# A change to a kernel

A Trainium2 kernel in raw Bass. Each change is traced through the code before it is run; then its result is given, and at the end why.

## The reference

~~~python
import numpy as np
import jax
import jax.numpy as jnp
def _softmax(x, axis=-1):
    return jax.nn.softmax(x, axis=axis)
def _gelu(x):
    return jax.nn.gelu(x, approximate=True)
def _silu(x):
    return jax.nn.silu(x)
def _sigmoid(x):
    return jax.nn.sigmoid(x)
def _layernorm(x, axis=-1, eps=1e-05):
    m = jnp.mean(x, axis=axis, keepdims=True)
    v = jnp.var(x, axis=axis, keepdims=True)
    return (x - m) / jnp.sqrt(v + eps)
def _scatter_add(tgt, idx, src, axis=0):
    return tgt.at[idx].add(src)
def _segment_sum(src, seg, n):
    return jax.ops.segment_sum(src, seg, n)
kernel_name = 'mk_seq_postln_d1_jaxref_r4_f37549'
def setup_inputs(seed: int=0):
    np.random.seed(seed)
    _w = jnp.asarray
    def _L0_attn_setup():
        import jax, jax.numpy as jnp
        import numpy as np
        B, T, H, DK, DV = (4, 512, 256, 256, 256)
        key = jax.random.key(seed)
        ks = jax.random.split(key, 9)
        s = lambda fan_in: 1.0 / np.sqrt(fan_in)
        return {'y_all': jax.random.normal(ks[0], (B, T, H), dtype=jnp.float32), 'Wq': jax.random.uniform(ks[1], (H, DK), jnp.float32, -s(H), s(H)), 'bq': jax.random.uniform(ks[2], (DK,), jnp.float32, -s(H), s(H)), 'Wk': jax.random.uniform(ks[3], (H, DK), jnp.float32, -s(H), s(H)), 'bk': jax.random.uniform(ks[4], (DK,), jnp.float32, -s(H), s(H)), 'Wv': jax.random.uniform(ks[5], (H, DV), jnp.float32, -s(H), s(H)), 'bv': jax.random.uniform(ks[6], (DV,), jnp.float32, -s(H), s(H)), 'Wo': jax.random.uniform(ks[7], (DV, H), jnp.float32, -s(DV), s(DV)), 'bo': jax.random.uniform(ks[8], (H,), jnp.float32, -s(DV), s(DV))}
    _L0_attn_in = _L0_attn_setup()
    def _L0_ffn_setup():
        import jax, jax.numpy as jnp
        import numpy as np
        BLOCK = 16
        _GRID = jnp.array([0.0, 0.5, 1.0, 1.5, 2.0, 3.0, 4.0, 6.0], dtype=jnp.float32)
        _MID = jnp.array([0.25, 0.75, 1.25, 1.75, 2.5, 3.5, 5.0], dtype=jnp.float32)
        def fp4_quant_dequant(x):
            shape = x.shape
            xb = x.reshape(shape[:-1] + (shape[-1] // BLOCK, BLOCK))
            scale = jnp.max(jnp.abs(xb), axis=-1, keepdims=True) / 6.0
            scale = jnp.maximum(scale, jnp.float32(1e-12))
            xn = xb / scale
            idx = jnp.searchsorted(_MID, jnp.abs(xn))
            q = _GRID[idx] * jnp.sign(xn) * scale
            return q.reshape(shape)
        def fp4_linear(x, w):
            xq = fp4_quant_dequant(x)
            wq = fp4_quant_dequant(w)
            return jnp.einsum('bsk,nk->bsn', xq, wq)
        key = jax.random.key(seed)
        k1, k2, k3, k4 = jax.random.split(key, 4)
        H, I = (256, 704)
        x = jax.random.normal(k1, (4, 1024, H), dtype=jnp.float32)
        w_gate = jax.random.normal(k2, (I, H), dtype=jnp.float32) * 0.02
        w_up = jax.random.normal(k3, (I, H), dtype=jnp.float32) * 0.02
        w_down = jax.random.normal(k4, (H, I), dtype=jnp.float32) * 0.02
        return {'x': x, 'w_gate': w_gate, 'w_up': w_up, 'w_down': w_down}
    _L0_ffn_in = _L0_ffn_setup()
    _d = {'L0_attn_y_all': _L0_attn_in['y_all'], 'L0_attn_Wq': _L0_attn_in['Wq'], 'L0_attn_bq': _L0_attn_in['bq'], 'L0_attn_Wk': _L0_attn_in['Wk'], 'L0_attn_bk': _L0_attn_in['bk'], 'L0_attn_Wv': _L0_attn_in['Wv'], 'L0_attn_bv': _L0_attn_in['bv'], 'L0_attn_Wo': _L0_attn_in['Wo'], 'L0_attn_bo': _L0_attn_in['bo'], 'L0_ffn_w_gate': _L0_ffn_in['w_gate'], 'L0_ffn_w_up': _L0_ffn_in['w_up'], 'L0_ffn_w_down': _L0_ffn_in['w_down']}
    _x0 = _d['L0_attn_y_all']
    _d['L0_attn_y_all'] = jax.random.normal(jax.random.fold_in(jax.random.key(seed), 1), (8, 2048, 256), dtype=_x0.dtype)
    del _x0
    return _d
def reference(L0_attn_y_all, L0_attn_Wq, L0_attn_bq, L0_attn_Wk, L0_attn_bk, L0_attn_Wv, L0_attn_bv, L0_attn_Wo, L0_attn_bo, L0_ffn_w_gate, L0_ffn_w_up, L0_ffn_w_down):
    def _L0_attn_ref(y_all, Wq, bq, Wk, bk, Wv, bv, Wo, bo):
        import jax, jax.numpy as jnp
        import numpy as np
        B, T, H, DK, DV = (4, 512, 256, 256, 256)
        dk = Wq.shape[1]
        q = (y_all @ Wq + bq) / jnp.sqrt(jnp.asarray(dk, y_all.dtype))
        k = y_all @ Wk + bk
        v = y_all @ Wv + bv
        scores = jnp.einsum('bqd,bkd->bqk', q, k)
        t = y_all.shape[1]
        causal = jnp.tril(jnp.ones((t, t), dtype=bool))
        scores = jnp.where(causal[None], scores, jnp.asarray(-jnp.inf, scores.dtype))
        w = jax.nn.softmax(scores, axis=-1)
        ctx = jnp.einsum('bqk,bkd->bqd', w, v)
        return ctx @ Wo + bo
    def _L0_ffn_ref(x, w_gate, w_up, w_down):
        import jax, jax.numpy as jnp
        import numpy as np
        BLOCK = 16
        _GRID = jnp.array([0.0, 0.5, 1.0, 1.5, 2.0, 3.0, 4.0, 6.0], dtype=jnp.float32)
        _MID = jnp.array([0.25, 0.75, 1.25, 1.75, 2.5, 3.5, 5.0], dtype=jnp.float32)
        def fp4_quant_dequant(x):
            shape = x.shape
            xb = x.reshape(shape[:-1] + (shape[-1] // BLOCK, BLOCK))
            scale = jnp.max(jnp.abs(xb), axis=-1, keepdims=True) / 6.0
            scale = jnp.maximum(scale, jnp.float32(1e-12))
            xn = xb / scale
            idx = jnp.searchsorted(_MID, jnp.abs(xn))
            q = _GRID[idx] * jnp.sign(xn) * scale
            return q.reshape(shape)
        def fp4_linear(x, w):
            xq = fp4_quant_dequant(x)
            wq = fp4_quant_dequant(w)
            return jnp.einsum('bsk,nk->bsn', xq, wq)
        gate = fp4_linear(x, w_gate)
        y = fp4_linear(x, w_up)
        h = jax.nn.silu(gate) * y
        return fp4_linear(h, w_down)
    x = L0_attn_y_all
    x = _layernorm(x + _L0_attn_ref(x, L0_attn_Wq, L0_attn_bq, L0_attn_Wk, L0_attn_bk, L0_attn_Wv, L0_attn_bv, L0_attn_Wo, L0_attn_bo), axis=-1)
    x = _layernorm(x + _L0_ffn_ref(x, L0_ffn_w_gate, L0_ffn_w_up, L0_ffn_w_down), axis=-1)
    return x
_drawn_inputs = setup_inputs
def setup_inputs(seed=0):
    import zlib
    import numpy as np
    out = dict(_drawn_inputs(seed))
    spreads = {}
    factors = {'L0_attn_Wq': 5.852,
     'L0_attn_bq': 8.0,
     'L0_attn_Wk': 5.786,
     'L0_attn_bk': 64.0,
     'L0_attn_bv': 2.707}
    for name, (base, spread) in spreads.items():
        noise = np.random.default_rng([zlib.crc32(name.encode()), seed]).standard_normal(out[name].shape)
        drawn = base * np.exp(spread * noise) if base else spread * noise
        out[name] = jnp.asarray(drawn.astype(out[name].dtype))
    for name, factor in factors.items():
        out[name] = (out[name] * factor).astype(out[name].dtype)
    return out
~~~

## The kernel

This version passes the check below. Parts that the changes do not touch are left out, as marked.

~~~python
import concourse.bass as bass
from concourse import mybir
from contextlib import ExitStack
F32 = mybir.dt.float32
F32R = mybir.dt.float32r
BF16 = mybir.dt.bfloat16
U32 = mybir.dt.uint32
ALU = mybir.AluOpType
ACT = mybir.ActivationFunctionType
AX = mybir.AxisListType
P = 128
BATCH, SEQ, H, INNER = 8, 2048, 256, 704
KH = H // P
TILES = SEQ // P
CHUNK = 4
ROWS = CHUNK * P
CHUNKS = TILES // CHUNK
BLOCK = 16
HALF = INNER // 2
# ... lines 20 to 25 stand in the diff
NUDGE = 1.0 + 2.0 ** -22
MAGIC = 1.5 * 2.0 ** 22
# ... lines 28 to 30 left out
FFN_TILES = 2 * INNER // P
def groups(i):
    return i // CHUNK + 1
# ... lines 34 to 40 stand in the diff
SETUP_BANKS = 4
GROUPS_BEFORE = [sum(groups(j) for j in range(i)) for i in range(TILES + 1)]
def program(nc, y, Wq, bq, Wk, bk, Wv, bv, Wo, bo, wg, wu, wd, out):
    ctx = ExitStack()
    with ctx:
        def sb(name, shape, dt=F32):
            return ctx.enter_context(nc.sbuf_tensor(name, shape, dt))
# ... lines 48 to 81 stand in the diff
        neg_max = sb("neg_max", [P, 1])
        exp_bias = sb("exp_bias", [P, 2])
# ... lines 84 to 89 left out
        hamax, hinv = (sb(n, [P, INNER // BLOCK]) for n in ("hamax", "hinv"))
        xscale, hscale = sb("xscale", [P, 2, H // BLOCK]), sb("hscale", [P, 2, INNER // BLOCK])
        psS = ctx.enter_context(nc.psum_tensor("psS", [P, CHUNKS * ROWS], F32))
        psA = ctx.enter_context(nc.psum_tensor("psA", [P, ROWS], F32))
        psB = ctx.enter_context(nc.psum_tensor("psB", [P, ROWS], F32))
        psC = ctx.enter_context(nc.psum_tensor("psC", [P, ROWS], F32))
        psO = ctx.enter_context(nc.psum_tensor("psO", [P, ROWS], F32))
        w_loaded = sem("w_loaded")
        ffn_loaded = sem("ffn_loaded")
        consts_set = sem("consts_set")
        prep = sem("prep")
        prep_pe = sem("prep_pe")
# ... lines 102 to 109 left out
        v_done = sem("v_done")
        turned_y = sem("turned_y")
        turned_x = sem("turned_x")
# ... lines 113 to 116 left out
        exp_done = sem("exp_done")
        pT_hi_set = sem("pT_hi_set")
        proj_hi_set = sem("proj_hi_set")
        v_hi_set = sem("v_hi_set")
        yT_hi_set = sem("yT_hi_set")
        xT_hi_set = sem("xT_hi_set")
        hT_hi_set = sem("hT_hi_set")
        silu_done = sem("silu_done")
# ... lines 125 to 127 left out
        pT_lo_set = sem("pT_lo_set")
        proj_lo_set = sem("proj_lo_set")
        v_lo_set = sem("v_lo_set")
        yT_lo_set = sem("yT_lo_set")
        xT_lo_set = sem("xT_lo_set")
# ... lines 133 to 139 left out
        h_scale = sem("h_scale")
        h_abs = sem("h_abs")
        h_magic = sem("h_magic")
        ln2 = sem("ln2")
# ... lines 144 to 150 stand in the diff
        x_quant = sem("x_quant")
        h_quant = sem("h_quant")
# ... lines 153 to 157 left out
        raw_qT, raw_kT, raw_vT = raw_q, raw_k, raw_v
        raw_bvb = raw[:, 2048:2048 + KH * P]
        raw_bkb = raw[:, 2304:2304 + KH * P]
        raw_bo = raw[0:1, 2560:2560 + H]
        raw_ones = raw[0:1, 2816:2816 + P]
        raw_bv, raw_bk, raw_bq = raw[:, 2944:2944 + KH], raw[:, 2946:2946 + KH], raw[:, 2948:2948 + KH]
        FW = FFN_TILES * H
# ... lines 165 to 171 stand in the diff
        w_banks = []
        for k in range(KH):
            for c in range(-(-FFN_TILES // CHUNK)):
                lo, hi = c * CHUNK, min((c + 1) * CHUNK, FFN_TILES)
# ... lines 176 to 185 left out
        value_bank, x_bank = score_bank(2), score_bank(3)
# ... lines 187 to 194 left out
        def blocks(ap, n=BLOCK):
            return ap.rearrange("p (b k) -> p b k", k=n)
# ... lines 197 to 200 left out
        def after_tile(it, t, each=1, more=0):
            return it * (TILES * each) + (t * each + more)
        def after_group(it, t, g):
            on, i = turns(t)
            return it * GROUPS_BEFORE[TILES] + (on * GROUPS_BEFORE[TILES] + GROUPS_BEFORE[i] + g)
        def after_piece(it, c, more):
            return it * (KH * CHUNKS) + (KH * c + more)
        def wait(eng, semaphore, value):
            if not (isinstance(value, int) and value <= 0):
                eng.wait_ge(semaphore, value)
# ... lines 211 to 214 left out
        def exists(tile, end):
            return tile >= 0 and (end is None or tile < end)
        def chunk_work(t, end=None):
# ... lines 218 to 234 stand in the diff
            return it * (16 * CHUNKS // 2) + 16 * (t // CHUNK // 2 + 1)
        def piece_dst(piece, q):
            c, m = piece
# ... lines 238 to 243 left out
        def _(sp):
# ... lines 245 to 277 left out
            for n in range(2):
                sp.wait_ge(y_loaded[n], 16 * (BATCH * CHUNKS // 2))
        @block.gpsimd
        def _(pool):
            pool.memset(ident[:, :], 0.0).then_inc(consts_set, 1)
# ... lines 283 to 302 stand in the diff
            pool.tensor_tensor(up, up, up_magic, ALU.add).then_inc(up_quant, 1)
            pool.wait_ge(up_quant, 2)
# ... lines 305 to 317 stand in the diff
                pool.tensor_tensor(yb[:, t % 2, :], y_in[:, t % (2 * CHUNK), :], vbias[:, :], ALU.add).then_inc(yb_set, 1)
            def quant_div(done, it, t, out, src, inv, n, scale, each, at):
                wait(pool, scale, after_tile(it, t, each, at))
                pool.tensor_tensor(blocks(out), blocks(src), spread(inv, n), ALU.mult).then_inc(done, 1)
# ... lines 322 to 330 left out
            def step(it, t, end=None):
                def has(lag):
                    return exists(t - lag, end)
                if has(4):
                    quant_div(h_quant, it, t - 4, hv, h, hinv[:, :], INNER // BLOCK, h_scale, 4, 4)
                if has(2):
                    quant_div(x_quant, it, t - 2, xv[:, :], nx1[:, (t - 2) % 6, :], xinv[:, :], H // BLOCK,
# ... lines 338 to 345 stand in the diff
                    wait(pool, h_quant, after_tile(it, t - 4, 4, 2))
                    pool.tensor_tensor(hp.bitcast(F32), hv, hp.bitcast(F32), ALU.subtract).then_inc(h_quant, 1)
                    h_times_scale(it, t - 4)
                if has(2):
                    wait(pool, x_magic, after_tile(it, t - 2, more=1))
# ... lines 351 to 365 left out
        def _(act):
            def copy_work(it, kind, which):
                if kind == "pair":
                    wait(act, turned_y, work_counted(it, kind, which))
                    act.activation(yT_hi[:, :, pair_cols(which)], psC[:, :].rearrange("p (k n) -> p k n", k=KH),
                                   ACT.Copy).then_inc(yT_hi_set, 1)
                else:
# ... lines 373 to 386 stand in the diff
            def step(it, t, end=None):
                def has(lag):
                    return exists(t - lag, end)
                on, i = turns(t)
# ... lines 391 to 402 left out
                def silu(a):
                    wait(act, gate_done, after_tile(it, t - 3, 2, a + 1))
                    wait(act, h_done, after_tile(it, t - 4, 2, a + 1))
                    act.activation(gate[:, a * HALF:(a + 1) * HALF], gate_bank(a)[:, 0:HALF],
                                   ACT.Silu).then_inc(silu_done, 1)
# ... lines 408 to 420 stand in the diff
                    act.activation(probs[:, t % 2, 0:(i + 1) * P], psS[:, 0:(i + 1) * P], ACT.Exp,
# ... lines 422 to 439 stand in the diff
                    act.activation(c2[:, t % 2, :], nz2[:, :], ACT.Identity, scale=-1.0, bias=mv2[:, 0:1]).then_inc(c2_set, 1)
                if has(7):
                    wait(act, rstd_set, t - 1)
                    wait(act, c2_set, after_tile(it, t - 7, more=1))
# ... lines 444 to 456 stand in the diff
                                   bias=mv1[:, 0:1]).then_inc(nx1_set, 1)
                if has(3):
# ... lines 459 to 465 left out
        def _(dve):
            count = [0]
            def link(ins):
                count[0] += 1
                ins.then_inc(prep, 1)
                dve.wait_ge(prep, count[0])
            def split(hi, lo, src):
                link(dve.tensor_copy(hi, src))
                link(dve.tensor_tensor(lo, src, hi.bitcast(F32), ALU.subtract))
            def w_scales(w, n, sixth=SIXTH):
                link(dve.tensor_reduce(wamax[:, n, :], blocks(w), AX.X, ALU.max, apply_absolute_value=True))
                link(dve.tensor_scalar(wscale[:, n, :], wamax[:, n, :], sixth, 6e-12 * sixth, ALU.mult, ALU.max))
# ... lines 478 to 501 stand in the diff
            link(dve.tensor_copy(raw_kT, psS[:, ROWS:ROWS + KH * H]))
            link(dve.tensor_copy(raw_vT, psS[:, 2 * ROWS:2 * ROWS + KH * H]))
# ... lines 504 to 509 left out
            w_magics(first, 0)
            assert count[0] == PREP_FIRST_M
# ... lines 512 to 523 stand in the diff
                    wait(dve, yT_hi_set, work_counted(it, kind, which))
                    dve.tensor_tensor(yT_lo[:, :, pair_cols(which)], psC[:, :].rearrange("p (k n) -> p k n", k=KH),
                                      yT_hi[:, :, pair_cols(which)].bitcast(F32), ALU.subtract).then_inc(yT_lo_set, 1)
                else:
                    wait(dve, proj_hi_set, work_counted(it, kind, which))
                    dve.scalar_tensor_tensor(out=piece_dst(which, qT_lo), in0=psC[:, :],
                                             scalar=qbias[:, which[1]:which[1] + 1],
                                             in1=piece_dst(which, qT_hi).bitcast(F32), op0=ALU.add,
                                             op1=ALU.subtract).then_inc(proj_lo_set, 1)
# ... lines 533 to 553 left out
            def step(it, t, end=None):
                def has(lag):
                    return exists(t - lag, end)
# ... lines 557 to 585 left out
                if has(4):
                    gated(t - 4, 1)
                    h_max(t - 4, 1)
                    wait(dve, h_scale, after_tile(it, t - 4, 4, 2))
# ... lines 590 to 603 stand in the diff
                    if has(4):
                        magics(h_magic, h_abs, t - 4, hp)
                if has(0):
                    for c in range(groups(i)):
                        wait(dve, scores_done, after_group(it, t, c + 1))
                        lo, hi = c * ROWS, min((c + 1) * ROWS, (i + 1) * P)
# ... lines 610 to 615 left out
                if has(6):
                    wait(dve, ln2, after_tile(it, t - 6, 3, 1))
                    dve.bn_stats(st2[:, :], nz2[:, :]).then_inc(ln2, 1)
                if has(0):
                    wait(dve, max_merged, after_tile(it, t, more=1))
                    wait(dve, row_shift_set, after_tile(it, t, more=1))
                    shift = row_shift[:, t % 2:t % 2 + 1]
# ... lines 623 to 654 stand in the diff
                    dve.reciprocal(row_inv[:, :], row_sum[:, (t - 1) % 2:(t - 1) % 2 + 1]).then_inc(ln1, 1)
                    wait(dve, pv_group, after_group(it, t, 0))
                    wait(dve, yb_set, after_tile(it, t - 1, more=1))
                    wait(dve, nx1_set, after_tile(it, t - 2, more=1))
# ... lines 659 to 671 left out
                if has(1) or has(6):
                    if has(1):
                        wait(dve, ln1, after_tile(it, t - 1, 4, 4))
                    if has(6):
# ... lines 676 to 683 stand in the diff
                    wait(dve, nx1_set, after_tile(it, t - 1, more=1))
                    block_max(x_scale, nx1[:, (t - 1) % 6, :], xamax[:, :])
# ... lines 686 to 702 left out
        def _(pe):
            def three(dst, a_hi, a_lo, b_hi, b_lo, first, last):
                pe.matmul(dst, a_hi, b_hi, start=first, stop=False)
# ... lines 706 to 712 stand in the diff
                        mm = pe.transpose(psS[:, n * ROWS + m * H + k * P:n * ROWS + m * H + (k + 1) * P],
                                          raw_w[:, k * H + m * P:k * H + (m + 1) * P], ident[:, :])
            mm.then_inc(prep_pe, 1)
            pe.wait_ge(prep, PREP_TURNED)
            def product(dst, a, b, extra=None):
                for k in range(KH):
                    mm = pe.matmul(dst, a(k), b(k), start=(k == 0), stop=(k == KH - 1 and extra is None))
                if extra is not None:
                    mm = pe.matmul(dst, *extra, start=False, stop=True)
                return mm
            def rows_of(w, k):
                return w[:, k * H:(k + 1) * H]
            def block_of(w, k, m):
                return w[:, k * H + m * P:k * H + (m + 1) * P]
            def spread_of(b, k):
                return b[:, k * P:(k + 1) * P]
            for m in range(KH):
                product(psS[:, m * H:(m + 1) * H], lambda k: block_of(raw_qT, k, m), lambda k: rows_of(raw_kT, k))
                product(psS[:, ROWS + m * H:ROWS + (m + 1) * H], lambda k: block_of(raw_vT, k, m),
                        lambda k: rows_of(raw_o, k))
                product(psS[:, 3 * ROWS + m:3 * ROWS + m + 1], lambda k: block_of(raw_kT, k, m),
                        lambda k: raw_bq[:, k:k + 1])
            product(psS[:, 3 * ROWS + KH:3 * ROWS + KH + 1], lambda k: spread_of(raw_bkb, k),
# ... lines 736 to 743 stand in the diff
                    for k in range(KH):
                        for j in range(2):
                            mm = pe.transpose(psC[:, (2 * k + j) * P:(2 * k + j + 1) * P],
                                              y_in[:, which % 4 * 2 + j, k * P:(k + 1) * P], ident[:, :])
                    mm.then_inc(turned_y, 1)
# ... lines 749 to 755 stand in the diff
                    mm.then_inc(proj_done, 1)
            pe.wait_ge(prep, PREP_ATTN)
            for n, work in enumerate(first_work):
# ... lines 759 to 784 left out
            def step(it, t, end=None):
                def has(lag):
                    return exists(t - lag, end)
                on, i = turns(t)
                tp = t - 1
                n = groups(turns(tp)[1]) if has(1) else 0
                ip = turns(tp)[1]
                def scores():
                    wait(pe, proj_lo_set, after_piece(it, t // CHUNK, KH))
# ... lines 794 to 808 stand in the diff
                def turn_p(g, freed):
                    if g < n:
                        if g == 0:
                            wait(pe, exp_done, after_tile(it, tp, more=1))
                        wait(pe, *freed)
                        for j in range(g * CHUNK, min((g + 1) * CHUNK, ip + 1)):
                            mm = pe.transpose(psAB(g)[:, (j % CHUNK) * P:(j % CHUNK + 1) * P],
                                              probs[:, tp % 2, j * P:(j + 1) * P], ident[:, :])
                        mm.then_inc(turned_p, 1)
                def with_v(g):
                    if 0 <= g < n:
                        wait(pe, pT_lo_set, after_group(it, tp, g + 1))
                        if g == 0:
                            wait(pe, v_lo_set, after_tile(it, tp, more=1))
                            if has(6):
                                wait(pe, ln2, after_tile(it, t - 6, 3, 1))
                            else:
                                wait(pe, ln1, after_tile(it, t - 2, 4, 2))
                        slot = (GROUPS_BEFORE[ip] + g) % 2
# ... lines 828 to 834 stand in the diff
                    for j in range(KD):
                        mm = pe.transpose(ps[:, j * P:(j + 1) * P],
                                          hq[:, (t - 5) % 2, a, j * P:(j + 1) * P], ident[:, :])
                    mm.then_inc(turned_h, 1)
                def half(dst, col):
                    for k in range(KH):
                        ks = slice(k * P, (k + 1) * P)
                        mm = three(dst[:, 0:HALF], xT_hi[:, ks], xT_lo[:, ks],
                                   wgu_hi[:, k, col:col + HALF], wgu_lo[:, k, col:col + HALF], k == 0, k == KH - 1)
                    return mm
# ... lines 845 to 905 stand in the diff
                        wait(pe, exp_done, after_tile(it, t, more=1))
                    half(gate_bank(0), 0).then_inc(gate_done, 1)
# ... lines 908 to 945 left out
~~~

## The check

Each version is built for the chip and then run in the instruction-level simulator with its race detector on. The run must end, and the outputs must be finite and agree with the reference within bounds. A version can fail by a data race, a semaphore race, a deadlock, NaN or inf, wrong values, a read of memory that it has not written, or a refusal by the build. The simulator fills memory that was never written with NaN and refuses most reads of bytes that still belong to an earlier tile.

## Change 1, to the kernel above

~~~diff
--- before.py
+++ after.py
@@ -20,6 +20,9 @@
 KD = 3
 HPAD = KD * P
 LAG = 7
+RING = CHUNKS + 1
+V_SLOTS = TILES + 1
+V_COLS = H + 2
 QSCALE = 1.0 / 16.0
 EPS = 1e-5
 SIXTH = 1.0 / 6.0
@@ -34,7 +37,7 @@
 PREP_TURNED = 8
 PREP_SCALES = PREP_TURNED + 4
 PREP_FIRST_M = PREP_SCALES + 7
-PREP_ATTN = PREP_FIRST_M + 8
+PREP_ATTN = PREP_FIRST_M + 9
 PREP_SECOND_M = PREP_ATTN + 2
 PREP_GU = PREP_SECOND_M + 3
 PREP_D = PREP_GU + 10
@@ -48,34 +51,32 @@
         def sem(name):
             return ctx.enter_context(nc.semaphore(name))
         wqk_hi, wqk_lo = sb("wqk_hi", [P, KH, H], F32R), sb("wqk_lo", [P, KH, H], F32R)
-        wvo_hi, wvo_lo = sb("wvo_hi", [P, KH, H], F32R), sb("wvo_lo", [P, KH, H], F32R)
+        wvo_hi, wvo_lo = sb("wvo_hi", [P, KH, V_COLS], F32R), sb("wvo_lo", [P, KH, V_COLS], F32R)
         wgu_hi, wgu_lo = sb("wgu_hi", [P, KH, 2 * INNER], F32R), sb("wgu_lo", [P, KH, 2 * INNER], F32R)
         wd_hi, wd_lo = sb("wd_hi", [P, 2 * KD, H], F32R), sb("wd_lo", [P, 2 * KD, H], F32R)
         qbias = sb("qbias", [P, KH])
-        shift_w = sb("shift_w", [P, H])
         shift_b = sb("shift_b", [P, 1])
         vbias = sb("vbias", [P, H])
         ident, ident_bf = sb("ident", [P, P]), sb("ident_bf", [P, P], BF16)
         mask = sb("mask", [P, P], BF16)
         minus_half = sb("minus_half", [P, 2])
         y_in = sb("y_in", [P, 2 * CHUNK, H])
-        yT_hi, yT_lo = sb("yT_hi", [P, KH, SEQ], F32R), sb("yT_lo", [P, KH, SEQ], F32R)
-        y_shift = sb("y_shift", [P, H])
+        yT_hi, yT_lo = sb("yT_hi", [P, KH, RING * ROWS], F32R), sb("yT_lo", [P, KH, RING * ROWS], F32R)
         qT_hi, qT_lo = sb("qT_hi", [P, 2, KH, ROWS], F32R), sb("qT_lo", [P, 2, KH, ROWS], F32R)
-        v_hi, v_lo = sb("v_hi", [P, TILES, H], F32R), sb("v_lo", [P, TILES, H], F32R)
+        v_hi, v_lo = sb("v_hi", [P, V_SLOTS, H], F32R), sb("v_lo", [P, V_SLOTS, H], F32R)
         pT_hi, pT_lo = sb("pT_hi", [P, 2, ROWS], F32R), sb("pT_lo", [P, 2, ROWS], F32R)
         probs = sb("probs", [P, 2, SEQ])
-        yb = sb("yb", [P, 2, H])
+        late = sb("late", [P, 6, H])
+        yb, xq, c2 = late[:, 0:2, :], late[:, 2:4, :], late[:, 4:6, :]
         z1, nx1 = sb("z1", [P, H]), sb("nx1", [P, 6, H])
         xv, xp = sb("xv", [P, H]), sb("xp", [P, H], F32R)
-        xq = sb("xq", [P, 2, H])
         xT_hi, xT_lo = sb("xT_hi", [P, H], F32R), sb("xT_lo", [P, H], F32R)
         ffn = sb("ffn", [P, 4, INNER])
         gate, h, hv = (ffn[:, n, :] for n in range(3))
         hp = ffn[:, 3, :].bitcast(F32R)
         hq = sb("hq", [P, 2, 2, HPAD])
         hT_hi, hT_lo = sb("hT_hi", [P, 2, HPAD], F32R), sb("hT_lo", [P, 2, HPAD], F32R)
-        nz2, c2, x2 = sb("nz2", [P, H]), sb("c2", [P, 2, H]), sb("x2", [P, 2, H])
+        nz2, x2 = sb("nz2", [P, H]), sb("x2", [P, 2, H])
         chunk_max = sb("chunk_max", [P, CHUNKS])
         table_probe = sb("table_probe", [P, 1])
         row_shift = sb("row_shift", [P, 2])
@@ -144,7 +145,6 @@
         c2_set = sem("c2_set")
         x2_done = sem("x2_done")
         yb_set = sem("yb_set")
-        y_shift_set = sem("y_shift_set")
         row_shift_set = sem("row_shift_set")
         var_set = sem("var_set")
         rstd_set = sem("rstd_set")
@@ -165,7 +165,8 @@
         DW = KH * INNER
         raw_gu = ffn[:, :, :].rearrange("p a n -> p (a n)")
         raw_d = nx1[:, :, :].rearrange("p a n -> p (a n)")[:, 0:DW]
-        w_magic = sb("w_magic", [P, 2, DW])
+        w_magic = (hq[:, :, :, :].rearrange("p s a n -> p (s a n)")[:, 0:DW],
+                   late[:, :, :].rearrange("p a n -> p (a n)")[:, 0:DW])
         wamax, wscale, wdiv, winv = (sb(n, [P, 2, DW // BLOCK]) for n in ("wamax", "wscale", "wdiv", "winv"))
         def setup_bank(n):
             return psS[:, (n % SETUP_BANKS) * ROWS:(n % SETUP_BANKS + 1) * ROWS]
@@ -218,17 +219,16 @@
             c, r = t // CHUNK + 1, t % CHUNK
             if not exists(c * CHUNK, end):
                 return []
-            work = [("pair", 2 * c), ("pair", 2 * c + 1), ("piece", (c, 0)), ("piece", (c, 1))]
-            if c % CHUNKS:
-                return [work[r]]
-            return work if r == CHUNK - 1 else []
+            return [[("pair", 2 * c), ("pair", 2 * c + 1), ("piece", (c, 0)), ("piece", (c, 1))][r]]
         def work_counted(it, kind, which):
             return after_pair(it, which) if kind == "pair" else after_piece(it, which[0], which[1] + 1)
         def work_split(kind):
             return yT_lo_set if kind == "pair" else proj_lo_set
         def pair_cols(pair):
-            n = pair % (TILES // 2)
-            return slice(n * 2 * P, (n + 1) * 2 * P)
+            c, n = divmod(pair, CHUNK // 2)
+            return slice(c % RING * ROWS + n * 2 * P, c % RING * ROWS + (n + 1) * 2 * P)
+        def chunk_cols(c, lo=0, hi=ROWS):
+            return slice(c % RING * ROWS + lo, c % RING * ROWS + hi)
         def after_pair(it, pair):
             return it * (TILES // 2) + pair + 1
         def y_landed(it, t):
@@ -283,20 +283,21 @@
             pool.memset(ident_bf[:, :], 0.0).then_inc(consts_set, 1)
             pool.memset(mask[:, :], 0.0).then_inc(consts_set, 1)
             pool.memset(minus_half[:, :], -0.5).then_inc(consts_set, 1)
-            pool.memset(hq[:, :, :, :], 0.0).then_inc(consts_set, 1)
             pool.memset(raw_ones, 1.0).then_inc(consts_set, 1)
             pool.memset(moments[:, :, :], 1.0).then_inc(consts_set, 1)
             for slot in range(2):
                 pool.memset(x2[:, slot, :], 0.0).then_inc(stored[slot], 16)
+            for w in (wvo_hi, wvo_lo):
+                pool.memset(w[:, :, H + 1:H + 2].bitcast(F32), 0.0).then_inc(consts_set, 1)
             pool.memset(wd_hi[:, :, :].bitcast(F32), 0.0).then_inc(consts_set, 1)
             pool.memset(wd_lo[:, :, :].bitcast(F32), 0.0).then_inc(consts_set, 1)
-            pool.wait_ge(consts_set, 9)
+            pool.wait_ge(consts_set, 10)
             for m in (ident, ident_bf):
                 pool.affine_select(out=m[:, :], in_=m[:, :], compare_op=ALU.not_equal, fill=1.0,
                                    base=0, pattern=[[-1, P]], channel_multiplier=1).then_inc(consts_set, 1)
             pool.affine_select(out=mask[:, :], in_=mask[:, :], compare_op=ALU.is_ge, fill=NEG,
                                base=0, pattern=[[-1, P]], channel_multiplier=1).then_inc(consts_set, 1)
-            up, up_magic = raw_gu[:, DW:FW], w_magic[:, 1, :]
+            up, up_magic = raw_gu[:, DW:FW], w_magic[1]
             pool.wait_ge(prep, PREP_SCALES)
             pool.tensor_tensor(blocks(up), blocks(up), spread(winv[:, 1, :], DW // BLOCK), ALU.mult).then_inc(up_quant, 1)
             pool.wait_ge(prep, PREP_SECOND_M)
@@ -305,13 +306,8 @@
             pool.tensor_tensor(up, up, up_magic, ALU.subtract).then_inc(up_quant, 1)
             pool.wait_ge(up_quant, 3)
             pool.tensor_tensor(blocks(up), blocks(up), spread(wscale[:, 1, :], DW // BLOCK), ALU.mult).then_inc(up_quant, 1)
-            def shift_product(it, t):
+            def residual(it, t):
                 wait(pool, y_loaded[(t // CHUNK) % 2], y_landed(it, t))
-                wait(pool, row_shift_set, after_tile(it, t))
-                pool.tensor_tensor(y_shift[:, :], y_in[:, t % (2 * CHUNK), :], shift_w[:, :],
-                                   ALU.mult).then_inc(y_shift_set, 1)
-            shift_product(0, 0)
-            def residual(it, t):
                 if t % CHUNK == CHUNK - 1:
                     wait(pool, turned_y, after_pair(it, 2 * (t // CHUNK) + 1))
                 wait(pool, ln1, after_tile(it, t - 2, 4, 2))
@@ -338,8 +334,6 @@
                               x_scale, 4, 3)
                 if has(0):
                     residual(it, t)
-                if has(-1):
-                    shift_product(it, t + 1)
                 if has(4):
                     wait(pool, h_magic, after_tile(it, t - 4, more=1))
                     pool.tensor_tensor(hv, hv, hp.bitcast(F32), ALU.add).then_inc(h_quant, 1)
@@ -373,14 +367,9 @@
                     wait(act, proj_done, work_counted(it, kind, which))
                     act.activation(piece_dst(which, qT_hi), psC[:, :], ACT.Identity,
                                    bias=qbias[:, which[1]:which[1] + 1]).then_inc(proj_hi_set, 1)
-            def sum_shift(it, t):
-                wait(act, y_shift_set, after_tile(it, t, more=1))
-                act.activation(y_shift[:, :], y_shift[:, :], ACT.Identity, bias=shift_b[:, :],
-                               accum_out=row_shift[:, t % 2:t % 2 + 1]).then_inc(row_shift_set, 1)
             act.wait_ge(prep, PREP_ATTN)
             for work in first_work:
                 copy_work(0, *work)
-            sum_shift(0, 0)
             for n, (bank, hi, _) in enumerate(w_banks):
                 act.wait_ge(prep_pe, 3 + n)
                 act.activation(hi, bank, ACT.Copy).then_inc(w_hi_set, 1)
@@ -408,13 +397,19 @@
                 def size_of(quant, tile, dst, src, done):
                     wait(act, quant, after_tile(it, tile, 4, 1))
                     act.activation(dst, src, ACT.Abs, scale=SPREAD).then_inc(done, 1)
+                if has(3):
+                    wait(act, turned_x, after_tile(it, t - 3, more=1))
+                    act.activation(xT_hi[:, :], x_bank[:, 0:H], ACT.Copy).then_inc(xT_hi_set, 1)
+                if has(0):
+                    wait(act, v_done, after_tile(it, t, more=1))
+                    act.activation(row_shift[:, t % 2:t % 2 + 1], value_bank[:, H:H + 1], ACT.Identity,
+                                   bias=shift_b[:, :]).then_inc(row_shift_set, 1)
+                    act.activation(v_hi[:, t % V_SLOTS, :], value_bank[:, 0:H], ACT.Copy).then_inc(v_hi_set, 1)
                 copy_p(0)
                 copy_p(1)
                 if has(4):
                     size_of(h_quant, t - 4, hp.bitcast(F32), hv, h_abs)
                 work = chunk_work(t, end)
-                if len(work) > 1:
-                    copy_work(it, *work[0])
                 if has(0):
                     wait(act, max_done, after_tile(it, t, more=1))
                     wait(act, turned_p, after_group(it, t - 1, 0))
@@ -422,18 +417,10 @@
                                    bias=exp_bias[:, t % 2:t % 2 + 1],
                                    accum_out=row_sum[:, t % 2:t % 2 + 1]).then_inc(exp_done, 1)
                 copy_p(2)
-                if len(work) > 1:
-                    copy_work(it, *work[1])
                 copy_p(3)
-                if has(0):
-                    wait(act, v_done, after_tile(it, t, more=1))
-                    act.activation(v_hi[:, i, :], value_bank[:, 0:H], ACT.Copy).then_inc(v_hi_set, 1)
-                if has(3):
-                    wait(act, turned_x, after_tile(it, t - 3, more=1))
-                    act.activation(xT_hi[:, :], x_bank[:, 0:H], ACT.Copy).then_inc(xT_hi_set, 1)
                 if has(2):
                     size_of(x_quant, t - 2, xp[:, :].bitcast(F32), xv[:, :], x_abs)
-                for item in work[0:1] if len(work) == 1 else work[2:3]:
+                for item in work:
                     copy_work(it, *item)
                 if has(6):
                     wait(act, ln2, after_tile(it, t - 6, 3, 3))
@@ -444,13 +431,9 @@
                     wait(act, stored[(t - 7) % 2], 16 * ((t - 7) // 2 + 1))
                     act.activation(x2[:, (t - 7) % 2, :], c2[:, (t - 7) % 2, :], ACT.Identity,
                                    scale=rstd2(t - 7)).then_inc(x2_done, 1)
-                if has(-1):
-                    sum_shift(it, t + 1)
                 if has(5):
                     copy_h(0)
                     copy_h(1)
-                if len(work) > 3:
-                    copy_work(it, *work[3])
                 if has(1):
                     wait(act, ln1, after_tile(it, t - 1, 4, 4))
                     act.activation(nx1[:, (t - 1) % 6, :], z1[:, :], ACT.Identity, scale=-1.0,
@@ -478,24 +461,24 @@
                 link(dve.tensor_scalar(wdiv[:, n, :], wamax[:, n, :], SIXTH * NUDGE, 1e-12 * NUDGE, ALU.mult, ALU.max))
                 link(dve.reciprocal(winv[:, n, :], wdiv[:, n, :]))
             def w_magics(w, n):
-                m = w_magic[:, n, :]
+                m = w_magic[n]
                 link(dve.tensor_scalar(m.bitcast(U32), w.bitcast(U32), EXPONENT, None, ALU.bitwise_and))
                 link(dve.tensor_scalar(m, m, MAGIC, MAGIC, ALU.mult, ALU.max))
             def w_div(w, n):
                 link(dve.tensor_tensor(blocks(w), blocks(w), spread(winv[:, n, :], DW // BLOCK), ALU.mult))
             def w_add(w, n):
-                link(dve.tensor_tensor(w, w, w_magic[:, n, :], ALU.add))
+                link(dve.tensor_tensor(w, w, w_magic[n], ALU.add))
             def w_subtract(w, n):
-                link(dve.tensor_tensor(w, w, w_magic[:, n, :], ALU.subtract))
+                link(dve.tensor_tensor(w, w, w_magic[n], ALU.subtract))
             def w_times_scale(w, n):
                 link(dve.tensor_tensor(blocks(w), blocks(w), spread(wscale[:, n, :], DW // BLOCK), ALU.mult))
             first, second, down = raw_gu[:, 0:DW], raw_gu[:, DW:FW], raw_d
             dve.wait_ge(w_loaded, 16 * 8)
             link(dve.tensor_scalar(raw_bq, raw_bq, QSCALE, None, ALU.mult))
-            dve.wait_ge(consts_set, 9)
+            dve.wait_ge(consts_set, 10)
             for k in range(KH):
                 for spread_b, b in ((raw_bvb, raw_bv), (raw_bkb, raw_bk)):
-                    link(dve.tensor_scalar(spread_b[:, k * P:(k + 1) * P], hq[:, 0, 0, 0:P], b[:, k:k + 1], None,
+                    link(dve.tensor_scalar(spread_b[:, k * P:(k + 1) * P], x2[:, 0, 0:P], b[:, k:k + 1], None,
                                            ALU.add))
             dve.wait_ge(prep_pe, 1)
             link(dve.tensor_scalar(raw_qT, psS[:, 0:KH * H], QSCALE, None, ALU.mult))
@@ -512,12 +495,12 @@
             dve.wait_ge(prep_pe, 2)
             split(wqk_hi[:, :, :].rearrange("p k n -> p (k n)"), wqk_lo[:, :, :].rearrange("p k n -> p (k n)"),
                   psS[:, 0:KH * H])
-            split(wvo_hi[:, :, :].rearrange("p k n -> p (k n)"), wvo_lo[:, :, :].rearrange("p k n -> p (k n)"),
-                  psS[:, ROWS:ROWS + KH * H])
+            split(wvo_hi[:, :, 0:H], wvo_lo[:, :, 0:H], blocks(psS[:, ROWS:ROWS + KH * H], H))
+            split(wvo_hi[:, :, H:H + 1], wvo_lo[:, :, H:H + 1],
+                  blocks(psS[:, 3 * ROWS + KH + 1:3 * ROWS + 2 * KH + 1], 1))
             link(dve.tensor_copy(vbias[:, :], psS[:, 2 * ROWS:2 * ROWS + H]))
-            link(dve.tensor_copy(shift_w[:, :], psS[:, 2 * ROWS + H:3 * ROWS]))
             link(dve.tensor_copy(qbias[:, :], psS[:, 3 * ROWS:3 * ROWS + KH]))
-            link(dve.tensor_scalar(shift_b[:, :], psS[:, 3 * ROWS + KH:3 * ROWS + KH + 1], 1.0 / H, None, ALU.mult))
+            link(dve.tensor_copy(shift_b[:, :], psS[:, 3 * ROWS + KH:3 * ROWS + KH + 1]))
             assert count[0] == PREP_ATTN
             def rest_of_work(it, kind, which):
                 if kind == "pair":
@@ -590,14 +573,22 @@
                     wait(dve, h_quant, after_tile(it, t - 6, 4, 4))
                     dve.tensor_scalar(hscale[:, t % 2, :], hamax[:, :], SIXTH * NUDGE, 1e-12 * NUDGE,
                                       ALU.mult, ALU.max).then_inc(h_scale, 1)
+                if has(4):
+                    wait(dve, h_scale, after_tile(it, t - 4, 4, 3))
+                    dve.reciprocal(hinv[:, :], hscale[:, t % 2, :]).then_inc(h_scale, 1)
+                if has(3):
+                    wait(dve, xT_hi_set, after_tile(it, t - 3, more=1))
+                    dve.tensor_tensor(xT_lo[:, :], x_bank[:, 0:H], xT_hi[:, :].bitcast(F32),
+                                      ALU.subtract).then_inc(xT_lo_set, 1)
+                if has(0):
+                    wait(dve, v_hi_set, after_tile(it, t, more=1))
+                    dve.tensor_tensor(v_lo[:, t % V_SLOTS, :], value_bank[:, 0:H], v_hi[:, t % V_SLOTS, :].bitcast(F32),
+                                      ALU.subtract).then_inc(v_lo_set, 1)
                 if has(6):
                     wait(dve, c2_set, after_tile(it, t - 7, more=1))
                     wait(dve, down_done, after_tile(it, t - 6, more=1))
                     dve.scalar_tensor_tensor(out=nz2[:, :], in0=nx1[:, (t - 6) % 6, :], scalar=rstd1(t - 6),
                                              in1=psO[:, 0:H], op0=ALU.mult, op1=ALU.subtract).then_inc(ln2, 1)
-                if has(4):
-                    wait(dve, h_scale, after_tile(it, t - 4, 4, 3))
-                    dve.reciprocal(hinv[:, :], hscale[:, t % 2, :]).then_inc(h_scale, 1)
                 rest_of_p(0)
                 rest_of_p(1)
                 def h_magics():
@@ -623,32 +614,16 @@
                     dve.tensor_scalar(exp_bias[:, t % 2:t % 2 + 1], neg_max[:, :], shift, shift,
                                       ALU.subtract, ALU.add).then_inc(max_done, 1)
                 work = chunk_work(t, end)
-                def rest_of_v():
-                    if has(0):
-                        wait(dve, v_hi_set, after_tile(it, t, more=1))
-                        dve.tensor_tensor(v_lo[:, i, :], value_bank[:, 0:H], v_hi[:, i, :].bitcast(F32),
-                                          ALU.subtract).then_inc(v_lo_set, 1)
-                def rest_of_x():
-                    if has(3):
-                        wait(dve, xT_hi_set, after_tile(it, t - 3, more=1))
-                        dve.tensor_tensor(xT_lo[:, :], x_bank[:, 0:H], xT_hi[:, :].bitcast(F32),
-                                          ALU.subtract).then_inc(xT_lo_set, 1)
                 if not (has(0) and groups(i) > 1):
                     h_magics()
-                if len(work) > 1:
-                    rest_of_work(it, *work[0])
                 if has(6):
                     wait(dve, ln2, after_tile(it, t - 6, 3, 2))
                     dve.bn_aggr(mv2, st2[:, :]).then_inc(ln2, 1)
                 rest_of_p(2)
-                if len(work) > 1:
-                    rest_of_work(it, *work[1])
                 rest_of_p(3)
-                rest_of_v()
-                rest_of_x()
                 if has(2):
                     magics(x_magic, x_abs, t - 2, xp[:, :])
-                for item in work[0:1] if len(work) == 1 else work[2:3]:
+                for item in work:
                     rest_of_work(it, *item)
                 if has(1):
                     wait(dve, exp_done, after_tile(it, t - 1, more=1))
@@ -676,8 +651,6 @@
                         wait(dve, ln2, after_tile(it, t - 6, 3, 3))
                     wait(dve, rstd_set, t - 1)
                     dve.tensor_scalar(ve[:, :], moments[:, :, 1], EPS, None, ALU.add).then_inc(var_set, 1)
-                if len(work) > 3:
-                    rest_of_work(it, *work[3])
                 if has(3):
                     gated(t - 3, 0)
                 if has(1):
@@ -706,7 +679,7 @@
                 pe.matmul(dst, a_hi, b_lo, start=False, stop=False)
                 return pe.matmul(dst, a_lo, b_hi, start=False, stop=last)
             pe.wait_ge(w_loaded, 16 * 8)
-            pe.wait_ge(consts_set, 12)
+            pe.wait_ge(consts_set, 13)
             for n, raw_w in enumerate((raw_q, raw_k, raw_v)):
                 for k in range(KH):
                     for m in range(KH):
@@ -736,8 +709,10 @@
                     lambda k: raw_bq[:, k:k + 1])
             product(psS[:, 2 * ROWS:2 * ROWS + H], lambda k: spread_of(raw_bvb, k), lambda k: rows_of(raw_o, k),
                     (raw_ones, raw_bo))
-            product(psS[:, 2 * ROWS + H:3 * ROWS], lambda k: spread_of(raw_bkb, k),
-                    lambda k: rows_of(raw_qT, k)).then_inc(prep_pe, 1)
+            for m in range(KH):
+                mm = product(psS[:, 3 * ROWS + KH + 1 + m:3 * ROWS + KH + 2 + m], lambda k: block_of(raw_qT, k, m),
+                             lambda k: raw_bk[:, k:k + 1])
+            mm.then_inc(prep_pe, 1)
             def do_work(it, kind, which):
                 if kind == "pair":
                     wait(pe, y_loaded[(which // 2) % 2], y_landed(it, 2 * which))
@@ -749,7 +724,7 @@
                 else:
                     c, m = which
                     wait(pe, yT_lo_set, after_pair(it, 2 * c + 1))
-                    cols = slice(c % CHUNKS * ROWS, (c % CHUNKS + 1) * ROWS)
+                    cols = chunk_cols(c)
                     for k in range(KH):
                         mm = three(psC[:, :], wqk_hi[:, k, m * P:(m + 1) * P], wqk_lo[:, k, m * P:(m + 1) * P],
                                    yT_hi[:, k, cols], yT_lo[:, k, cols], k == 0, k == KH - 1)
@@ -794,15 +769,20 @@
                     q = slice((i % CHUNK) * P, (i % CHUNK + 1) * P)
                     par = (t // CHUNK) % 2
                     for c in range(groups(i)):
-                        if has(4):
+                        if c == 2:
+                            wait(pe, v_lo_set, after_tile(it, t, more=1))
+                        elif c == 3:
+                            wait(pe, xT_lo_set, after_tile(it, t - 3, more=1))
+                        elif has(4):
                             wait(pe, h_done if c % 2 else silu_done, after_tile(it, t - 4, 2, c // 2 + 1))
                         elif c == 0:
                             wait(pe, exp_done, after_tile(it, t - 1, more=1))
                         lo, hi = c * ROWS, min((c + 1) * ROWS, (i + 1) * P)
+                        keys = chunk_cols(on * CHUNKS + c, 0, hi - lo)
                         diagonal = c == groups(i) - 1
                         for k in range(KH):
                             mm = three(psS[:, lo:hi], qT_hi[:, par, k, q], qT_lo[:, par, k, q],
-                                       yT_hi[:, k, lo:hi], yT_lo[:, k, lo:hi], k == 0, k == KH - 1 and not diagonal)
+                                       yT_hi[:, k, keys], yT_lo[:, k, keys], k == 0, k == KH - 1 and not diagonal)
                         if diagonal:
                             mm = pe.matmul(psS[:, hi - P:hi], ident_bf[:, :], mask[:, :], start=False, stop=True)
                         mm.then_inc(scores_done, 1)
@@ -828,7 +808,8 @@
                         for j in range(g * CHUNK, min((g + 1) * CHUNK, ip + 1)):
                             cols = slice((j % CHUNK) * P, (j % CHUNK + 1) * P)
                             mm = three(psO[:, 0:H], pT_hi[:, slot, cols], pT_lo[:, slot, cols],
-                                       v_hi[:, j, :], v_lo[:, j, :], j == 0, j == ip)
+                                       v_hi[:, (tp - ip + j) % V_SLOTS, :], v_lo[:, (tp - ip + j) % V_SLOTS, :],
+                                       j == 0, j == ip)
                         mm.then_inc(pv_group, 1)
                 def turn_h(a):
                     ps = psA if a == 0 else psB
@@ -845,61 +826,46 @@
                 before = pT_lo_set, after_group(it, t - 1, 0)
                 last_a = (hT_lo_set, after_tile(it, t - 6, 2, 1)) if has(6) else before
                 last_b = (hT_lo_set, after_tile(it, t - 6, 2, 2)) if has(6) else before
-                turn_p(0, last_a)
-                turn_p(1, last_b)
-                if has(0):
-                    scores()
-                work = chunk_work(t, end)
-                def next_chunk(m):
-                    if m < len(work):
-                        if m > 0:
-                            wait(pe, work_split(work[m - 1][0]), work_counted(it, *work[m - 1]))
-                        elif t > 0 and chunk_work(t - 1):
-                            wait(pe, work_split(chunk_work(t - 1)[-1][0]), work_counted(it, *chunk_work(t - 1)[-1]))
-                        do_work(it, *work[m])
-                next_chunk(0)
-                if n > 1:
-                    with_v(0)
-                turn_p(2, (pT_lo_set, after_group(it, tp, 1)))
-                if n > 2:
-                    with_v(1)
-                next_chunk(1)
-                turn_p(3, (pT_lo_set, after_group(it, tp, 2)))
-                def values():
-                    if groups(i) > 2:
-                        wait(pe, exp_done, after_tile(it, t, more=1))
-                    if has(4):
-                        wait(pe, silu_done, after_tile(it, t - 4, 2, 2))
-                    else:
-                        wait(pe, v_lo_set, after_tile(it, t - 1, more=1))
-                    for k in range(KH):
-                        cols = slice(i * P, (i + 1) * P)
-                        mm = three(value_bank[:, 0:H], yT_hi[:, k, cols], yT_lo[:, k, cols],
-                                   wvo_hi[:, k, :], wvo_lo[:, k, :], k == 0, k == KH - 1)
-                    mm.then_inc(v_done, 1)
-                last_first = n == 2 and groups(i) > 2
-                if last_first:
-                    with_v(n - 1)
-                if has(0):
-                    values()
                 if has(3):
                     wait(pe, x_quant, after_tile(it, t - 3, 4, 4))
                     wait(pe, h_done, after_tile(it, t - 4, 2, 2))
                     for k in range(KH):
                         mm = pe.transpose(x_bank[:, k * P:(k + 1) * P], xq[:, (t - 3) % 2, k * P:(k + 1) * P], ident[:, :])
                     mm.then_inc(turned_x, 1)
-                next_chunk(2)
+                if has(0):
+                    if has(4):
+                        wait(pe, silu_done, after_tile(it, t - 4, 2, 2))
+                    else:
+                        wait(pe, v_lo_set, after_tile(it, t - 1, more=1))
+                    for k in range(KH):
+                        cols = chunk_cols(t // CHUNK, t % CHUNK * P, t % CHUNK * P + P)
+                        mm = three(value_bank[:, 0:V_COLS], yT_hi[:, k, cols], yT_lo[:, k, cols],
+                                   wvo_hi[:, k, :], wvo_lo[:, k, :], k == 0, k == KH - 1)
+                    mm.then_inc(v_done, 1)
+                turn_p(0, last_a)
+                turn_p(1, last_b)
+                if has(0):
+                    scores()
+                for kind, which in chunk_work(t, end):
+                    if t > 0:
+                        before = chunk_work(t - 1)[0]
+                        wait(pe, work_split(before[0]), work_counted(it, *before))
+                    do_work(it, kind, which)
+                if n > 1:
+                    with_v(0)
+                turn_p(2, (pT_lo_set, after_group(it, tp, 1)))
+                if n > 2:
+                    with_v(1)
+                turn_p(3, (pT_lo_set, after_group(it, tp, 2)))
                 if n > 3:
                     with_v(2)
-                if not last_first:
-                    with_v(n - 1)
+                with_v(n - 1)
                 if has(5):
                     wait(pe, h_quant, after_tile(it, t - 5, 4, 4))
                     if has(1):
                         wait(pe, pT_lo_set, after_group(it, t, 0))
                     turn_h(0)
                     turn_h(1)
-                next_chunk(3)
                 if has(3):
                     wait(pe, xT_lo_set, after_tile(it, t - 3, more=1))
                     if has(0):
~~~

### Trace

1. The diff in order.
 - Constants: `RING` = 5, `V_SLOTS` = 17, `V_COLS` = 258; `PREP_ATTN` goes up by one.
 - Buffers: `wvo_hi/lo` gain two columns. `shift_w` and `y_shift` go. `yT` becomes a ring of five chunks and `v` gets 17 slots. `yb`, `xq`, `c2` become views of `late`.
 - `y_shift_set` goes. `w_magic` becomes two views, of `hq` and `late`.
 - Chunk work is now one item a step, and `pair_cols`/`chunk_cols` index the ring.
 - Pool: the `hq` memset goes, two `wvo` memsets come, the count is 10, and the shift product goes.
 - ACT: `xT_hi`, `row_shift` and `v_hi` move ahead of `copy_p`.
 - DVE setup: `w_magic[n]`, the zero source is `x2`, and `wvo` splits in two. DVE step: `xT_lo`, `v_lo` and `reciprocal` move up.
 - PE: constant count 13, new one-column products in bank 3, turning of x and `values` before the scores, new score waits, ring and slot reads.

2. Setup counts. Pool memsets on `consts_set` are ident, ident_bf, mask, minus_half, raw_ones, moments, two `wvo`, two `wd`: 10. Three `affine_select`s make 13, and PE waits for 13. DVE drops the `shift_w` copy (−1) and gains one `split` (+2), so `PREP_ATTN` at +9 instead of +8 agrees with its assertion.

3. Who writes the spread source `x2[:, 0, 0:P]`? The Pool memset adds 16 to `stored[0]`, not to `consts_set`. The DVE waits for `consts_set` 10, which needs all four later memsets on the same Pool queue. The Trainium skill's GPSIMD reference says Pool cores may run ahead of each other, but an instruction completes only when all eight cores have signalled; each core does its share of the `x2` memset before its share of `wd_lo`. The data is therefore there by count 10. The detector's view of that chain rests on in-order completion of one queue; a small doubt remains.

4. Shift arithmetic. The old path summed 256 products, each with bias/256. The new column is (Wq scaled)·bk, `block_of(raw_qT, k, m)` times `raw_bk[:, k:k + 1]`, landing at bank 3 columns 3 and 4 for m = 0 and 1. The split reads `3 * ROWS + KH + 1` to `3 * ROWS + 2 * KH + 1`, which is 3 to 5. `shift_b` is column 2, now undivided and added once. Column 257 of `wvo` is zeroed by Pool in both halves, so all 258 columns are written. The output is 1032 bytes, within one bank. This agrees.

5. Is `% RING` safe if `it` stands for a rolled batch loop of 16 tiles? `nx1[:, (t - 6) % 6, :]` already uses period 6, and 16 is no multiple of 6: a tile 21 would be written in slot 3 and read as tile 5 in slot 5. The passing code therefore cannot carry a static `t` over a 16-tile trip, and `wait(act, rstd_set, t - 1)` has no `it` term either. With running `t`, batch 0 holds ring chunks 0 to 3, chunk 4 fills slot 4, and chunk 5, written during chunk 4, fills slot 0 after batch 0's scores. The key slice `on * CHUNKS + c` names the same slots.

6. Value slots: tile 17 writes slot 0, last read by `with_v` for tile 15 at step 16. ACT writes it after `v_done` of tile 17, and PE issued that product after step 16's `with_v`. TensorE matmuls complete in program order by the skill's TensorE page, so the read precedes the write.

7. Banks. `values` now writes bank 2 before the scores. From t = 4 it waits for `silu_done` of t−4, whose gate products followed `exp_done` of t−1 on PE. For t below 4 only bank 0 holds scores. Group 2 waits for `v_lo_set` of t and group 3 for `xT_lo_set` of t−3; both readers finish before the overwrite. Group 3 exists only at i ≥ 12, so t−3 exists. No cycle shows: ACT and DVE split x and v ahead of the probabilities, as PE now produces them.

8. `late` as scratch: Pool's last read of `up_magic` is the subtract, and Pool waits `up_quant` 3 before going on; `yb` comes later on Pool. `c2` is first written at step 6, long down the chain. DVE takes `w_magic[1]` before `PREP_SECOND_M`. This holds.

9. `hq` as scratch. It has 2·2·384 = 1536 columns. `DW` = 2·704 = 1408, and `w_magic[0]` is `[:, 0:DW]`, columns 0 to 1407. Each half holds `HALF` = 352 values and 32 padding columns: 352–383, 736–767, 1120–1151 and 1504–1535 in the flat order. The removed line `pool.memset(hq[:, :, :, :], 0.0)` was the printed writer of all four pads.

10. Who writes the pads now? The first three lie below 1408 and receive finite magics. The fourth, 1504–1535 (slot 1, a = 1), lies above 1408. `h_times_scale` is in left-out lines, but its source `hp` has 704 values a tile, two halves of 352, so no source elements exist for padding. No printed line writes 1504–1535.

11. Who reads it? `turn_h(1)` loops j over `KD` = 3 and transposes `hq[:, (t - 5) % 2, a, j * P:(j + 1) * P]`; j = 2 covers columns 256–383 of the half, padding included. At t = 5 slot 0 is read: its pads are finite and meet zero rows of `wd`, contributing 0. At t = 6 slot 1, a = 1 is read, and columns 352–383 are the simulator's NaN. They land on partitions 96–127 of `psB`. The down product's lines are left out, but `wd_hi` and `wd_lo` are zeroed to serve as padded rows; NaN times zero is NaN, so zero weights do not hide it. Unless the run stops at it first, it would reach `psO`, then `nz2` and the output of tile 1.

12. Weighing. Step 11 happens on every schedule once tile 1 reaches the down product. The `x2` question in step 3 is only a doubt, and the ring, banks and counts close. The forecast is NaN arising from the unwritten tail of `hq`, left when the memset was replaced by a 1408-column scratch view.

Verdict before the run: it produces NaN or inf (chance of passing: 7 in 100).

### Result

The version produced NaN or inf.

~~~text
NonfiniteError: psB has 4096 nan elements, 8.333333333333332%
~~~

## Trying a fix

Steps 9 to 11 found it: the 4096 NaN elements are `hq` columns 1504–1535, 32 columns by 128 partitions, and 8.33 percent is 4096 of the 128 by 384 elements `turn_h(1)` puts in `psB`. Only that tail needs its zeros back; the `w_magic` view can stay.

~~~diff
--- before.py
+++ after.py
@@ -284,4 +284,5 @@
             pool.memset(mask[:, :], 0.0).then_inc(consts_set, 1)
             pool.memset(minus_half[:, :], -0.5).then_inc(consts_set, 1)
+            pool.memset(hq[:, 1, 1, HALF:HPAD], 0.0).then_inc(consts_set, 1)
             pool.memset(raw_ones, 1.0).then_inc(consts_set, 1)
             pool.memset(moments[:, :, :], 1.0).then_inc(consts_set, 1)
@@ -292,5 +293,5 @@
             pool.memset(wd_hi[:, :, :].bitcast(F32), 0.0).then_inc(consts_set, 1)
             pool.memset(wd_lo[:, :, :].bitcast(F32), 0.0).then_inc(consts_set, 1)
-            pool.wait_ge(consts_set, 10)
+            pool.wait_ge(consts_set, 11)
             for m in (ident, ident_bf):
                 pool.affine_select(out=m[:, :], in_=m[:, :], compare_op=ALU.not_equal, fill=1.0,
@@ -476,5 +477,5 @@
             dve.wait_ge(w_loaded, 16 * 8)
             link(dve.tensor_scalar(raw_bq, raw_bq, QSCALE, None, ALU.mult))
-            dve.wait_ge(consts_set, 10)
+            dve.wait_ge(consts_set, 11)
             for k in range(KH):
                 for spread_b, b in ((raw_bvb, raw_bv), (raw_bkb, raw_bk)):
@@ -680,5 +681,5 @@
                 return pe.matmul(dst, a_lo, b_hi, start=False, stop=last)
             pe.wait_ge(w_loaded, 16 * 8)
-            pe.wait_ge(consts_set, 13)
+            pe.wait_ge(consts_set, 14)
             for n, raw_w in enumerate((raw_q, raw_k, raw_v)):
                 for k in range(KH):
~~~

The memset fills the one padding range that `w_magic[0]` misses, and PE waits for it before any transpose. The other three pads hold finite magics that meet zero rows of `wd`. The new increment makes 11 memsets and 14 constants, and all three printed waits follow. No space is added. The remaining risk is a later fault in the ring, the value slots or the moved score waits, which the NaN at tile 1 would have hidden. Chance of passing: 84 in 100.

The patched version passed the check.

The run confirms that a written tail removes the NaN; the patched version was not run on a chip. The patch cures the fault and keeps both scratch views, giving up only part of the dropped fill. The other three padding ranges keep finite magics and rely on the zeroed rows of `wd_hi` and `wd_lo`, likely so, as the down product is left out. The old fill of all of `hq`, with the same counts, would also serve.

## Why change 1 failed

The deciding rule is the simulator's: it fills memory that was never written with NaN, and here `turn_h(1)` transposed that fill into `psB`, where it was reported. Before the change the fill of the whole of `hq` protected these columns. On a chip the outcome is unclear (not run). Finite leftovers would meet the rows of `wd_hi` and `wd_lo` that the setup zeroes, likely adding nothing, whereas leftover NaN or infinity bits would survive a product with zero.

The trace in hindsight. The forecast was right. Steps 9 to 11 decided it, and they hold as far as the run reached. Step 10 rested on the left-out `h_times_scale`, and step 11's path on to `psO` and the output on the left-out down product; the message stops at `psB`. The `x2` doubt of step 3, the ring, the value slots and the bank waits stand unchanged in the patched version, which settles them for the check and not for a chip.

To carry over. When a change drops a buffer's zero fill and reuses the buffer as scratch, compare the flat extent of the scratch with every padded column that later reads cover, and find a writer for each range.
